# Edge pass: double-buffered row staging by chunk parity, per-chunk loading of the window bases, and a bf16 run penalty

A Trainium2 kernel in raw Bass, reviewed for correctness before it was run.

## The reference

~~~python
import numpy as np
import jax
import jax.numpy as jnp
def _softmax(x, axis=-1):
    return jax.nn.softmax(x, axis=axis)
def _gelu(x):
    return jax.nn.gelu(x, approximate=True)
def _silu(x):
    return jax.nn.silu(x)
def _sigmoid(x):
    return jax.nn.sigmoid(x)
def _layernorm(x, axis=-1, eps=1e-05):
    m = jnp.mean(x, axis=axis, keepdims=True)
    v = jnp.var(x, axis=axis, keepdims=True)
    return (x - m) / jnp.sqrt(v + eps)
def _scatter_add(tgt, idx, src, axis=0):
    return tgt.at[idx].add(src)
def _segment_sum(src, seg, n):
    return jax.ops.segment_sum(src, seg, n)
kernel_name = 'mk_gnn_preln_d1_gnn_r8_719f78'
def setup_inputs(seed: int=0):
    np.random.seed(seed)
    _w = jnp.asarray
    def _rec_inputs():
        import jax
        import jax.numpy as jnp
        _gk = jax.random.key(seed)
        x = -0.000202 + 1 * jax.random.normal(jax.random.fold_in(_gk, 1), (12500, 128), jnp.float32)
        _s = jax.random.randint(jax.random.fold_in(_gk, 2), (100000,), 0, 12500, jnp.int32)
        _d = jax.random.randint(jax.random.fold_in(_gk, 3), (100000,), 0, 12500, jnp.int32)
        _loop = jnp.arange(12500, dtype=jnp.int32)
        src = jnp.concatenate([_s, _d, _loop])
        dst = jnp.concatenate([_d, _s, _loop])
        _o = jnp.argsort(dst, stable=True)
        src = src[_o]
        dst = dst[_o]
        edge_attr_128 = -8.513e-05 + 0.999844 * jax.random.normal(jax.random.fold_in(_gk, 12), (212500, 128), jnp.float32)
        edge_weight1 = jax.random.uniform(jax.random.fold_in(_gk, 13), (212500, 1), jnp.float32, 0.0, 0.999998)
        return (x, src, dst, edge_attr_128, edge_weight1)
    x, src, dst, edge_attr_128, edge_weight1 = _rec_inputs()
    def _L0_gnn_setup():
        import jax, jax.numpy as jnp
        import numpy as np
        import math
        NUM_HEADS = 8
        HEAD_DIM = 16
        SCALE = 1.0 / math.sqrt(HEAD_DIM)
        def _segment_softmax(logits, seg, num):
            m = jax.ops.segment_max(logits, seg, num_segments=num)
            m = jax.lax.stop_gradient(jnp.where(jnp.isfinite(m), m, 0.0))
            e = jnp.exp(logits - m[seg])
            den = jax.ops.segment_sum(e, seg, num_segments=num)
            den = jnp.where(den == 0, 1.0, den)
            return e / den[seg]
        key = jax.random.key(seed)
        ks = jax.random.split(key, 9)
        N, E, F = (6250, 80000, 128)
        node_h = jax.random.normal(ks[0], (N, F), jnp.float32)
        edge_h = jax.random.normal(ks[1], (E, F), jnp.float32)
        distance = jax.random.uniform(ks[2], (E, 1), jnp.float32, minval=0.1, maxval=1.0)
        src = jax.random.randint(ks[3], (E,), 0, N, jnp.int32)
        dst = jax.random.randint(ks[4], (E,), 0, N, jnp.int32)
        def lin(k):
            kw, kb = jax.random.split(k)
            W = jax.random.normal(kw, (F, F), jnp.float32) / math.sqrt(F)
            b = jax.random.normal(kb, (F,), jnp.float32) * 0.02
            return (W, b)
        Wq, bq = lin(ks[5])
        Wk, bk = lin(ks[6])
        Wv, bv = lin(ks[7])
        Wo, bo = lin(ks[8])
        lam = jnp.array(1.0, jnp.float32)
        return dict(node_h=node_h, edge_h=edge_h, distance=distance, Wq=Wq, bq=bq, Wk=Wk, bk=bk, Wv=Wv, bv=bv, Wo=Wo, bo=bo, lam=lam, src=src, dst=dst)
    _L0_gnn_all = _L0_gnn_setup()
    _L0_gnn_in = {k: v for k, v in _L0_gnn_all.items() if k in ('Wq', 'bq', 'Wk', 'bk', 'Wv', 'bv', 'Wo', 'bo', 'lam')}
    del _L0_gnn_all
    return {'x': x, 'src': src, 'dst': dst, 'edge_attr_128': edge_attr_128, 'edge_weight1': edge_weight1, 'L0_gnn_Wq': _L0_gnn_in['Wq'], 'L0_gnn_bq': _L0_gnn_in['bq'], 'L0_gnn_Wk': _L0_gnn_in['Wk'], 'L0_gnn_bk': _L0_gnn_in['bk'], 'L0_gnn_Wv': _L0_gnn_in['Wv'], 'L0_gnn_bv': _L0_gnn_in['bv'], 'L0_gnn_Wo': _L0_gnn_in['Wo'], 'L0_gnn_bo': _L0_gnn_in['bo'], 'L0_gnn_lam': _L0_gnn_in['lam']}
def reference(x, src, dst, edge_attr_128, edge_weight1, L0_gnn_Wq, L0_gnn_bq, L0_gnn_Wk, L0_gnn_bk, L0_gnn_Wv, L0_gnn_bv, L0_gnn_Wo, L0_gnn_bo, L0_gnn_lam):
    import jax
    import jax.numpy as jnp
    def _L0_gnn_ref(node_h, edge_h, distance, Wq, bq, Wk, bk, Wv, bv, Wo, bo, lam, src, dst):
        import jax, jax.numpy as jnp
        import numpy as np
        import math
        NUM_HEADS = 8
        HEAD_DIM = 16
        SCALE = 1.0 / math.sqrt(HEAD_DIM)
        def _segment_softmax(logits, seg, num):
            m = jax.ops.segment_max(logits, seg, num_segments=num)
            m = jax.lax.stop_gradient(jnp.where(jnp.isfinite(m), m, 0.0))
            e = jnp.exp(logits - m[seg])
            den = jax.ops.segment_sum(e, seg, num_segments=num)
            den = jnp.where(den == 0, 1.0, den)
            return e / den[seg]
        N = node_h.shape[0]
        q = (node_h @ Wq.T + bq).reshape(N, NUM_HEADS, HEAD_DIM)
        k = (edge_h @ Wk.T + bk).reshape(-1, NUM_HEADS, HEAD_DIM)
        v = (node_h @ Wv.T + bv).reshape(N, NUM_HEADS, HEAD_DIM)
        qs, qd = (q[src], q[dst])
        in_m = jnp.sum(qs * k, axis=-1)
        out_m = jnp.sum(qd * k, axis=-1)
        diag_m = jnp.sum(qs * qd, axis=-1)
        att = jnp.power(distance, lam)
        score = (_segment_softmax(in_m * SCALE, dst, N) + _segment_softmax(out_m * SCALE, dst, N) + _segment_softmax(diag_m * SCALE, dst, N)) * att
        h = jax.ops.segment_sum(score[..., None] * v[dst], dst, num_segments=N)
        h = h.reshape(N, NUM_HEADS * HEAD_DIM)
        out = h @ Wo.T + bo
        return jax.nn.leaky_relu(out, negative_slope=0.1)
    h = jnp.maximum(_layernorm(x, axis=-1), 0.0)
    x = x + _L0_gnn_ref(h, edge_attr_128, edge_weight1, L0_gnn_Wq, L0_gnn_bq, L0_gnn_Wk, L0_gnn_bk, L0_gnn_Wv, L0_gnn_bv, L0_gnn_Wo, L0_gnn_bo, L0_gnn_lam, src, dst)
    return x
_drawn_inputs = setup_inputs
def setup_inputs(seed=0):
    import zlib
    import numpy as np
    out = dict(_drawn_inputs(seed))
    spreads = {}
    factors = {'L0_gnn_bq': 40.855, 'L0_gnn_bk': 64.0, 'L0_gnn_bv': 3.508, 'L0_gnn_bo': 5.336}
    for name, (base, spread) in spreads.items():
        noise = np.random.default_rng([zlib.crc32(name.encode()), seed]).standard_normal(out[name].shape)
        drawn = base * np.exp(spread * noise) if base else spread * noise
        out[name] = jnp.asarray(drawn.astype(out[name].dtype))
    for name, factor in factors.items():
        out[name] = (out[name] * factor).astype(out[name].dtype)
    return out
~~~

## The kernel before

This version passed the check below.

Parts that the change does not touch are left out, as marked.

~~~python
from contextlib import ExitStack
import concourse.bass as bass
from concourse import mybir
ALU = mybir.AluOpType
ACT = mybir.ActivationFunctionType
AX_X = mybir.AxisListType.X
F32 = mybir.dt.float32
I32 = mybir.dt.int32
BF16 = mybir.dt.bfloat16
P = 128
N, E, F = 12500, 212500, 128
H, D = 8, 16
SCALE = 1.0 / D ** 0.5
EPS = 1e-5
SLOPE = 0.1
NT = -(-N // P)
NPAD = P * NT
HALF = NT // 14
NSTEP = NT // HALF
NCH = -(-E // (P * P))
T = NCH * P
EPAD = P * T
SUP = 16
NSUP = P // SUP
GRP = 4
NG = SUP // GRP
CH = 3 * H
CPS = CH // NSUP
W1 = P + 1
ROW = 3 * CH
BIG = 1e30
NN = NT + 1
NCOL = NCH * NSUP
LB = 11
NB = NN // LB
TINY = 2.0 ** -63
assert NCOL >= NN and NB * LB == NN and NB % 2
def need(eng, sem, n):
    if not isinstance(n, int) or n > 0:
        eng.wait_ge(sem, n)
def gnn_kernel(nc, x, idx, dst_rows, dst_prev, dst_first, ea, dist, wqvT, bqv, wkT, bk, woT, bo, lam, ident_in,
               iota_in, square_in, out):
    q_tab = nc.dram_tensor("q_tab", (NPAD + P, F), F32, kind="Internal").ap()
    near_tab = nc.dram_tensor("near_tab", (3, EPAD), BF16, kind="Internal").ap()
    v_tab = nc.dram_tensor("v_tab", (NPAD, F), F32, kind="Internal").ap()
    state = nc.dram_tensor("state", (EPAD, ROW), F32, kind="Internal").ap()
# ... lines 47 to 51 left out
    with ExitStack() as ctx:
        def sb(name, shape, dt=F32):
            return ctx.enter_context(nc.sbuf_tensor(name, shape, dt))
        def sem(name):
            return ctx.enter_context(nc.semaphore(name))
        ident = sb("ident", [P, P])
        wk_sb = sb("wk_sb", [P, F])
        bk3_sb = sb("bk3_sb", [3, GRP * F], BF16)
        ones3_sb = sb("ones3_sb", [3, P], BF16)
        square_sb = sb("square_sb", [5, P], BF16)
        bases = sb("bases", [1, T], I32)
        first_f = sb("first_f", [P, T])
        nid = sb("nid", [P, NCOL + 1])
        nidh = sb("nidh", [P, NCOL])
        pen = sb("pen", [P, T])
        att = sb("att", [P, T])
        last_i = sb("last_i", [P, NT + 1], I32)
        has = sb("has", [P, NT])
        fix_i = sb("fix_i", [P, 1], I32)
        whole_pen = sb("whole_pen", [P, 1])
        cont_pen = sb("cont_pen", [P, 1])
        node_pass(nc, locals())
        rows = sb("rows", [P, P, ROW])
        edge_pass(nc, locals(), rows)
        finish_runs(nc, locals(), rows)
        out_pass(nc, locals())
def node_pass(nc, env):
    ident, wk_sb, bk3_sb, ones3_sb, square_sb, bases, first_f, nid, nidh = (env[k] for k in (
        "ident", "wk_sb", "bk3_sb", "ones3_sb", "square_sb", "bases", "first_f", "nid", "nidh"))
    pen, att, fix_i, whole_pen, cont_pen = (env[k] for k in ("pen", "att", "fix_i", "whole_pen", "cont_pen"))
    x_v, q_v, v_v, q_tab, dst_rows, dst_prev, dst_first, near_tab = (env[k] for k in (
        "x_v", "q_v", "v_v", "q_tab", "dst_rows", "dst_prev", "dst_first", "near_tab"))
    NLOAD = 9
    with ExitStack() as ctx:
        def sb(name, shape, dt=F32):
            return ctx.enter_context(nc.sbuf_tensor(name, shape, dt))
        def psum(name, shape):
            return ctx.enter_context(nc.psum_tensor(name, shape, F32))
        def sem(name):
            return ctx.enter_context(nc.semaphore(name))
# ... lines 92 to 102 left out
        qv_ps = psum("qv_ps", [P, 8, 2 * F])
        dst_i = sb("dst_i", [P, 2, T], I32)
        dst_f = sb("dst_f", [P, T])
        prev_f = sb("prev_f", [P, T])
# ... lines 107 to 144 left out
        dst_in = sem("dst_in")
        first_in = sem("first_in")
        step = sem("step")
        ln_ready = sem("ln_ready")
# ... lines 149 to 151 left out
        bk_out = sem("bk_out")
        near_ready = sem("near_ready")
        near_out = sem("near_out")
        zeros_ready = sem("zeros_ready")
        block = ctx.enter_context(nc.Block())
        @block.sync
        def _(sp):
            sp.dma_start(dst_i[:, 0, :], dst_rows.rearrange("(p c) i -> p (c i)", p=P)).then_inc(dst_in, 16)
            sp.dma_start(dst_i[:, 1, :], dst_prev).then_inc(dst_in, 16)
            sp.dma_start(first_i[:, :], dst_first.to_broadcast([P, T])).then_inc(first_in, 16)
            sp.dma_start(bases[:, :], dst_first).then_inc(first_in, 16)
            sp.dma_start(ident[:, :], env["ident_in"]).then_inc(consts, 16)
            sp.dma_start(nid[:, :], env["iota_in"]).then_inc(consts, 16)
            sp.dma_start(wqv_sb[:, :], env["wqvT"]).then_inc(consts, 16)
            sp.dma_start(bqv_sb[:, :], env["bqv"].to_broadcast([P, 2 * F])).then_inc(consts, 16)
            sp.dma_start(wk_sb[:, :], env["wkT"]).then_inc(consts, 16)
            sp.dma_start(bk_f[:, :], env["bk"]).then_inc(consts, 16)
            sp.dma_start(square_sb[:, :], env["square_in"]).then_inc(consts, 16)
            sp.dma_start(lam_sb[:, :], env["lam"].to_broadcast([P, 1])).then_inc(consts, 16)
            sp.dma_start(dist_sb[:, :], env["dist"]).then_inc(consts, 16)
            def step_pair(w):
                for b in range(2):
                    k = 2 * w + b
                    need(sp, h_ready, k - 1)
                    sp.dma_start(xs[:, b, :, :], x_v[:, bass.ds(k * HALF * F, HALF * F)]).then_inc(x_in[b], 16)
            def store_pair(w):
                for b in range(2):
                    k = 2 * w + b
                    sp.wait_ge(qv_copied, k + 1)
                    sp.dma_start(q_v[:, bass.ds(k * HALF * F, HALF * F)], qs[:, b, :, :]).then_inc(q_out[b], 16)
                    sp.dma_start(v_v[:, bass.ds(k * HALF * F, HALF * F)], vs[:, b, :, :]).then_inc(q_out[b], 16)
            step_pair(0)
            with sp.Fori(1, NSTEP // 2) as w:
                step_pair(w)
                store_pair(w - 1)
            store_pair(NSTEP // 2 - 1)
            sp.wait_ge(bk_ready, 1)
            for j in range(3):
                for g in range(GRP):
                    sp.dma_start(bk3_sb[j:j + 1, g * F:(g + 1) * F], bk_parts[:, j, :]).then_inc(bk_out, 16)
            sp.wait_ge(zeros_ready, 1)
            sp.dma_start(q_tab[NPAD:NPAD + P, :], zeros[:, :]).then_inc(bk_out, 16)
# ... lines 194 to 197 left out
            sp.wait_ge(near_out, 48)
            sp.wait_ge(bk_out, 16 * (3 * GRP + 1))
            for b in range(2):
                sp.wait_ge(q_out[b], 32 * (NSTEP // 2))
# ... lines 202 to 242 left out
        def _(dve):
            nc.vector.memset(eps_sb[:, :], EPS).then_inc(made, 1)
            nc.vector.memset(ones3_sb[:, :], 1.0).then_inc(made, 1)
            nc.vector.memset(zeros[:, :], 0.0).then_inc(zeros_ready, 1)
            def normalise(k, b):
# ... lines 248 to 262 left out
            def take_qv(k, w, b):
                dve.wait_ge(qv_ready, k + 1)
                need(dve, q_out[b], 32 * w)
                for o, c0 in ((qs, 0), (vs, F)):
                    c = nc.vector.tensor_tensor(o[:, b, :, :], qv_ps[:, 0:HALF, c0:c0 + F],
                                                bqv_sb[:, None, c0:c0 + F].to_broadcast([P, HALF, F]), ALU.add)
                c.then_inc(qv_copied, 1)
            def pair(w):
                for b in range(2):
                    k = 2 * w + b
                    node_stats(k, w, b)
                    normalise(k, b)
                    take_qv(k, w, b)
            dve.wait_ge(first_in, 32)
            nc.vector.tensor_copy(first_f[:, :], first_i[:, :]).then_inc(step, 1)
            dve.wait_ge(consts, 16 * NLOAD)
            nc.vector.tensor_scalar(nidh[:, :], nid[:, 0:NCOL], 0.5, None, ALU.add).then_inc(step, 1)
            dve.wait_ge(dst_in, 32)
            nc.vector.tensor_copy(dst_f[:, :], dst_i[:, 0, :]).then_inc(step, 1)
            nc.vector.tensor_copy(prev_f[:, :], dst_i[:, 1, :]).then_inc(step, 1)
            dve.wait_ge(step, 4)
            nc.vector.tensor_scalar(clipped[:, :], dist_sb[:, :], TINY, None, ALU.max).then_inc(clipped_ready, 1)
            nc.vector.tensor_scalar(lam0[:, :], lam_sb[:, :], 0.0, None, ALU.is_le).then_inc(step, 1)
            nc.vector.tensor_tensor(same[:, :], dst_f[:, :], prev_f[:, :], ALU.is_equal).then_inc(step, 1)
            dve.wait_ge(step, 6)
            nc.vector.tensor_scalar(pen[:, :], same[:, :], -1.0, BIG, ALU.add, ALU.mult).then_inc(step, 1)
            nc.vector.tensor_copy(nfirst[:, 1:2], dst_f[:, 0:1]).then_inc(step, 1)
            dve.wait_ge(step, 8)
            nc.vector.tensor_tensor(prev_f[:, :], dst_f[:, :], nfirst[:, 1:2].to_broadcast([P, T]), ALU.is_equal
                                    ).then_inc(step, 1)
            dve.wait_ge(step, 9)
            nc.vector.tensor_reduce(nfirst[:, 0:1], prev_f[:, :], AX_X, ALU.add).then_inc(step, 1)
            nc.vector.tensor_copy(cont_pen[:, :], pen[:, 0:1]).then_inc(step, 1)
            dve.wait_ge(step, 11)
            nc.vector.tensor_scalar(nfirst[:, 2:3], nfirst[:, 0:1], float(T), -1.0, ALU.is_equal, ALU.add
                                    ).then_inc(step, 1)
            dve.wait_ge(step, 12)
            nc.vector.scalar_tensor_tensor(out=whole_pen[:, :], in0=nfirst[:, 2:3], scalar=BIG, in1=cont_pen[:, :],
                                           op0=ALU.mult, op1=ALU.add).then_inc(step, 1)
            nc.vector.tensor_tensor(nfirst[:, 3:4], nfirst[:, 0:1], nid[:, NCOL:NCOL + 1], ALU.add).then_inc(step, 1)
            dve.wait_ge(step, 14)
            nc.vector.tensor_copy(fix_i[:, :], nfirst[:, 3:4]).then_inc(step, 1)
# ... lines 305 to 317 left out
            nc.vector.tensor_tensor(rel[:, :].rearrange("p (c i) -> p c i", i=P),
                                    dst_f[:, :].rearrange("p (c i) -> p c i", i=P),
                                    dst_f[:, ::P].unsqueeze(2).to_broadcast([P, NCH, P]), ALU.subtract
                                    ).then_inc(step, 1)
            dve.wait_ge(step, 20)
# ... lines 323 to 329 left out
            dve.wait_ge(step, 24)
            nc.vector.tensor_copy(near[:, 0, :], high_i[:, :]).then_inc(near_ready, 1)
            nc.vector.tensor_copy(near[:, 1, :], low_i[:, :]).then_inc(near_ready, 1)
            nc.vector.tensor_scalar(keep[:, :], dist_sb[:, :], TINY, lam0[:, 0:1], ALU.is_ge, ALU.max
                                    ).then_inc(step, 1)
            dve.wait_ge(step, 25)
            dve.wait_ge(power_ready, 1)
            nc.vector.tensor_tensor(att[:, :], power[:, :], keep[:, :], ALU.mult).then_inc(step, 1)
def edge_pass(nc, env, rows):
    ident, wk_sb, bk3_sb, ones3_sb, square_sb, bases, first_f, nid, nidh = (env[k] for k in (
        "ident", "wk_sb", "bk3_sb", "ones3_sb", "square_sb", "bases", "first_f", "nid", "nidh"))
    pen, att, last_i, has = (env[k] for k in ("pen", "att", "last_i", "has"))
    q_tab, idx, ea, state_v, near_tab, dst_rows = (env[k] for k in (
        "q_tab", "idx", "ea", "state_v", "near_tab", "dst_rows"))
    near_v = near_tab.rearrange("j (p t) -> j p t", p=P)
    with ExitStack() as ctx:
        def sb(name, shape, dt=F32):
            return ctx.enter_context(nc.sbuf_tensor(name, shape, dt))
        def psum(name, shape):
            return ctx.enter_context(nc.psum_tensor(name, shape, F32))
        def sem(name):
            return ctx.enter_context(nc.semaphore(name))
        ea_sb = sb("ea_sb", [P, 2, SUP * P])
        idx_sb = sb("idx_sb", [P, 2, SUP], I32)
        near_sb = sb("near_sb", [5, 2, SUP * P], BF16)
        window = sb("window", [P, NG, GRP, F])
        onehot = sb("onehot", [P, 2, GRP * P])
        qpair = sb("qpair", [P, NG, 2, GRP * F])
        prod = sb("prod", [P, 2, 3, GRP * F])
        logits = sb("logits", [P, 2, CH, P])
        staged = sb("staged", [P, CPS, P])
        pen3 = sb("pen3", [P, CPS, W1])
        terms = sb("terms", [P, 4, CPS, W1])
        sums = sb("sums", [P, 3, CPS, W1])
        diffs = sb("diffs", [P, 2, CPS, P])
        shifted = sb("shifted", [P, CPS, P])
        sign_out = sb("sign_out", [P, T], BF16)
        signs = sb("signs", [P, NCOL])
        tile_f = sb("tile_f", [P, NN])
        tile_i = sb("tile_i", [P, NN], I32)
        tile_b = sb("tile_b", [P, 2, LB], I32)
        cnt = sb("cnt", [P, NN])
        last_f = sb("last_f", [P, NN])
        rows_i = ea_sb[:, :, 0:LB * P].bitcast(I32)
        k_ps = psum("k_ps", [P, 2, GRP * F])
        qd_ps = psum("qd_ps", [P, 2, GRP * F])
        sq_ps = psum("sq_ps", [P, 2, GRP * P])
        t_ps = psum("t_ps", [P, 4, P])
        ea_in = [sem("ea_in0"), sem("ea_in1")]
        idx_in = [sem("idx_in0"), sem("idx_in1")]
        near_in = [sem("near_in0"), sem("near_in1")]
        q_in = [sem(f"q_in{g}") for g in range(NG)]
        window_in = [sem(f"window_in{g}") for g in range(NG)]
        squares_ready = sem("squares_ready")
        onehot_ready = sem("onehot_ready")
        k_ready = sem("k_ready")
        qd_ready = sem("qd_ready")
        qd_copied = sem("qd_copied")
        prods_ready = sem("prods_ready")
# ... lines 389 to 397 left out
        sums_ready = sem("sums_ready")
        rows_ready = sem("rows_ready")
        rows_out = sem("rows_out")
        ones_ready = sem("ones_ready")
        pool_turns = sem("pool_turns1")
        signs_ready = sem("signs_ready")
        step = sem("tile_step")
        batch_ready = sem("batch_ready")
        rows_in = [sem("rows_in0"), sem("rows_in1")]
        rows_used = sem("rows_used")
        le_ready = sem("le_ready")
        print("SBUF left", nc.sbuf_bytes_remaining() if callable(nc.sbuf_bytes_remaining) else nc.sbuf_bytes_remaining)
        block = ctx.enter_context(nc.Block())
        def over_chunks(eng, pair):
            for c in range(2):
                pair(c, 0)
                with eng.Fori(1, NSUP // 2) as h:
                    pair(c, h)
            with eng.Fori(2, NCH) as c:
                pair(c, 0)
                with eng.Fori(1, NSUP // 2) as h:
                    pair(c, h)
        def scanned(c, h, b):
            if isinstance(c, int) and isinstance(h, int) and (c - 1) * NSUP + 2 * h + b < 1:
                return None
            return None if isinstance(c, int) and c == 0 else (c - 1) * NSUP + 2 * h + b - 1
        @block.sync
        def _(sp):
            def pair(c, h):
                for b in range(2):
                    u = c * NSUP + 2 * h + b
                    need(sp, prods_ready, NG * (u - 1))
                    sp.dma_start(idx_sb[:, b, :], idx[bass.ds(u, 1), :, :].rearrange("a p n -> (a p) n")
                                 ).then_inc(idx_in[b], 16)
                    sp.dma_start(near_sb[0:3, b, :].rearrange("j (r i) -> j r i", r=SUP),
                                 near_v[:, bass.ds((2 * h + b) * SUP, SUP), bass.ds(c * P, P)]
                                 ).then_inc(near_in[b], 16)
                    sp.dma_start(ea_sb[:, b, :], ea[bass.ds(u, 1), :, :].rearrange("a p n -> (a p) n")
                                 ).then_inc(ea_in[b], 16)
                    for g in range(NG):
                        _, base = nc.values_load_multi_w_load_instructions(
                            bases[0:1, bass.ds(u * SUP + g * GRP, GRP)], engines=(mybir.EngineType.SP,),
                            min_val=0, max_val=N, skip_runtime_bounds_check_because="dst is a node's number")
                        need(sp, prods_ready, NG * (u - 1) + g + 1)
                        for j in range(GRP):
                            sp.dma_start(window[:, g, j, :], q_tab[bass.ds(base[j], P), :]
                                         ).then_inc(window_in[g], 16)
            sp.wait_ge(ones_ready, 1)
            over_chunks(sp, pair)
        @block.gpsimd
        def _(pool):
            def pair(c, h):
                for b in range(2):
                    w = c * (NSUP // 2) + h
                    u = 2 * w + b
                    pool.wait_ge(idx_in[b], 16 * (w + 1))
                    for g in range(NG):
                        need(pool, prods_ready, NG * (u - 1) + g + 1)
                        pool.sem_inc(pool_turns, 1)
                        for j in range(GRP):
                            pool.indirect_dma_start(
                                out=qpair[:, g, 0, j * F:(j + 1) * F], out_offset=None, in_=q_tab,
                                in_offset=bass.IndirectOffsetOnAxis(
                                    ap=idx_sb[:, b, g * GRP + j:g * GRP + j + 1], axis=0)
                            ).then_inc(q_in[g], 16)
            over_chunks(pool, pair)
            def batch(m, b):
                pool.wait_ge(batch_ready, m + 1)
                pool.sem_inc(pool_turns, 1)
                for j in range(LB):
                    pool.indirect_dma_start(out=rows_i[:, b, j * P:(j + 1) * P], out_offset=None, in_=dst_rows,
                                            in_offset=bass.IndirectOffsetOnAxis(ap=tile_b[:, b, j:j + 1], axis=0)
                                            ).then_inc(rows_in[b], 16)
            with pool.Fori(0, NB // 2) as m:
                batch(2 * m, 0)
                batch(2 * m + 1, 1)
            batch(NB - 1, 0)
        @block.tensor
        def _(pe):
# ... lines 477 to 493 left out
            def pick(n, u, g):
                pe.wait_ge(window_in[g], 16 * GRP * (u + 1))
                need(pe, qd_copied, n - 1)
                pe.wait_ge(onehot_ready, n + 1)
# ... lines 498 to 519 left out
            over_chunks(pe, pair)
            with pe.Fori(NCOL - NSUP - 1, NCOL) as v:
                turn(v)
        @block.scalar
        def _(act):
            def pick_mask(n, g):
                act.wait_ge(squares_ready, n + 1)
                need(act, qd_ready, n - 1)
                nc.scalar.activation(onehot[:, g % 2, :], sq_ps[:, g % 2, :], ACT.Relu, bias=1.0, scale=-1.0
                                     ).then_inc(onehot_ready, 1)
            def take_qd(n, u, g):
                act.wait_ge(qd_ready, n + 1)
                need(act, prods_ready, n - NG + 1)
                nc.scalar.copy(qpair[:, g, 1, :], qd_ps[:, g % 2, :]).then_inc(qd_copied, 1)
            def count_tiles(u):
                need(act, signs_ready, u)
                nc.scalar.activation(sign_out[:, :], first_f[:, :], ACT.Sign, bias=nidh[:, bass.ds(u, 1)],
                                     scale=-1.0, accum_out=signs[:, bass.ds(u, 1)]).then_inc(signs_ready, 1)
            def stage(v):
                c, s = v // NSUP, v % NSUP
                act.wait_ge(logits_ready, NG * NSUP * (c + 1))
                nc.scalar.copy(staged[:, :, :],
                               logits[:, bass.ds(c % 2, 1), bass.ds(s * CPS, CPS), :].rearrange(
                                   "p a c i -> p (a c) i")).then_inc(staged_ready, 1)
                nc.scalar.copy(pen3[:, :, 1:W1],
                               pen[:, None, bass.ds(c * P, P)].to_broadcast([P, CPS, P]))
                act.wait_ge(rows_ready, v + 1)
                nc.scalar.copy(terms[:, 1:4, :, 0:1].rearrange("p k c o -> p k (c o)"),
                               rows[:, P - 1, :].rearrange("p (k c) -> p k c", k=3)[:, :, bass.ds(s * CPS, CPS)])
            def take_turned(v):
                act.wait_ge(turned, v + 1)
                nc.scalar.copy(terms[:, 1, :, 1:W1], t_ps[:, 0:CPS, :]).then_inc(terms_ready, 1)
            def exps(v):
                act.wait_ge(diffs_ready, v + 1)
                nc.scalar.activation(terms[:, 0:3:2, :, 1:W1], diffs[:, :, :, :], ACT.Exp, scale=SCALE
                                     ).then_inc(exps_ready, 1)
            def take_sums(v, stored=0):
                s = v % NSUP
                act.wait_ge(sums_ready, v + 1)
                need(act, rows_out, 16 * stored)
                nc.scalar.copy(
                    rows[:, :, :].rearrange("p i (k c) -> p k c i", k=3)[:, :, bass.ds(s * CPS, CPS), :],
                    sums[:, :, :, 1:W1]).then_inc(rows_ready, 1)
            def pair(c, h):
                for b in range(2):
                    u = c * NSUP + 2 * h + b
                    v = scanned(c, h, b)
                    n = NG * u
                    pick_mask(n, 0)
                    pick_mask(n + 1, 1)
                    if v is not None:
                        stage(v)
                    take_qd(n, u, 0)
                    if v is not None:
                        take_turned(v)
                    pick_mask(n + 2, 2)
                    take_qd(n + 1, u, 1)
                    if v is not None:
                        exps(v)
                    pick_mask(n + 3, 3)
                    take_qd(n + 2, u, 2)
                    count_tiles(u)
                    take_qd(n + 3, u, 3)
                    if v is not None:
                        take_sums(v, c - 1 if isinstance(h, int) and b == 1 else 0)
                        if isinstance(h, int) and b == 0:
                            store(c - 2)
            def store(c):
                act.wait_ge(rows_ready, NSUP * (c + 1) + 1)
                act.dma_start(state_v[:, bass.ds(c * P * ROW, P * ROW)],
                              rows[:, :, :].rearrange("p i r -> p (i r)")).then_inc(rows_out, 16)
            def unit(v, stored=0):
                stage(v)
                take_turned(v)
                exps(v)
                take_sums(v, stored)
            act.wait_ge(ones_ready, 3)
            over_chunks(act, pair)
            unit(NCOL - NSUP - 1)
            store(NCH - 2)
            unit(NCOL - NSUP, NCH - 1)
            with act.Fori(NCOL - NSUP + 1, NCOL) as v:
                unit(v)
            store(NCH - 1)
            act.wait_ge(rows_out, 16 * NCH)
        @block.vector
        def _(dve):
            nc.vector.memset(near_sb[:, :, :], 1.0).then_inc(ones_ready, 1)
            nc.vector.memset(rows[:, P - 1, 0:CH], -BIG)
            nc.vector.memset(rows[:, P - 1, CH:ROW], 0.0).then_inc(rows_ready, 1)
            nc.vector.memset(pen3[:, :, 0:1], -BIG).then_inc(ones_ready, 1)
            nc.vector.memset(terms[:, 0, :, 0:1], 0.0).then_inc(ones_ready, 1)
            def products(c, h, b, g):
                u = c * NSUP + 2 * h + b
                n = NG * u + g
                dve.wait_ge(q_in[g], 16 * GRP * (u + 1))
                need(dve, logits_ready, n - 1)
                dve.wait_ge(k_ready, n + 1)
                dve.wait_ge(qd_copied, n + 1)
                nc.vector.tensor_tensor(prod[:, g % 2, 0:2, :],
                                        k_ps[:, g % 2, :].unsqueeze(1).to_broadcast([P, 2, GRP * F]),
                                        qpair[:, g, :, :], ALU.mult)
                nc.vector.tensor_tensor(prod[:, g % 2, 2, :], qpair[:, g, 0, :], qpair[:, g, 1, :], ALU.mult
                                        ).then_inc(prods_ready, 1)
            def logits_of(c, h, b, g):
                dve.wait_ge(prods_ready, NG * (c * NSUP + 2 * h + b) + g + 1)
                if isinstance(h, int) and h + b + g == 0 and (not isinstance(c, int) or c > 1):
                    dve.wait_ge(staged_ready, NSUP * (c - 1))
                o = logits[:, bass.ds(c % 2, 1), :, bass.ds((2 * h + b) * SUP + g * GRP, GRP)].rearrange(
                    "p o (a c) r -> p (o a) r c", a=3)
                nc.vector.tensor_reduce(o, prod[:, g % 2, :, :].rearrange("p a (r c d) -> p a r c d", r=GRP, d=D),
                                        AX_X, ALU.add).then_inc(logits_ready, 1)
            def running_max(v):
                dve.wait_ge(rows_ready, v + 1)
                dve.wait_ge(terms_ready, v + 1)
                nc.vector.tensor_tensor_scan(sums[:, 0, :, :].rearrange("p c i -> p (c i)"),
# ... lines 636 to 671 left out
            over_chunks(dve, pair)
            dve.wait_ge(signs_ready, NCOL)
            nc.vector.tensor_scalar(last_f[:, :], signs[:, 0:NN], 0.5, T // 2 - 1.0, ALU.mult, ALU.add
                                    ).then_inc(step, 1)
# ... lines 676 to 680 left out
            def hand_over(m, b):
                nc.vector.tensor_copy(tile_b[:, b, :], tile_i[:, bass.ds(m * LB, LB)]).then_inc(batch_ready, 1)
            hand_over(0, 0)
            hand_over(1, 1)
# ... lines 685 to 688 left out
            def count(m, b, done):
# ... lines 690 to 694 left out
                dve.wait_ge(le_ready, m + 1)
                nc.vector.tensor_reduce(cnt[:, bass.ds(m * LB, LB)], le, AX_X, ALU.add).then_inc(rows_used, 1)
            def two_counts(m):
                for b in range(2):
                    count(2 * m + b, b, 16 * LB * (m + 1))
                    hand_over(2 * m + b + 2, b)
            dve.wait_ge(logits_ready, NG * NCOL)
            two_counts(0)
            with dve.Fori(1, NB // 2 - 1) as m:
# ... lines 704 to 714 left out
def finish_runs(nc, env, rows):
    ident, fix_i, whole_pen, cont_pen, state = (env[k] for k in (
        "ident", "fix_i", "whole_pen", "cont_pen", "state"))
    with ExitStack() as ctx:
        def sb(name, shape, dt=F32):
            return ctx.enter_context(nc.sbuf_tensor(name, shape, dt))
        def psum(name, shape):
            return ctx.enter_context(nc.psum_tensor(name, shape, F32))
        def sem(name):
            return ctx.enter_context(nc.semaphore(name))
# ... lines 725 to 754 left out
        def _(pool):
            pool.indirect_dma_start(out=fix[:, :, :].rearrange("p k c -> p (k c)"), out_offset=None, in_=state,
                                    in_offset=bass.IndirectOffsetOnAxis(ap=fix_i[:, 0:1], axis=0)
                                    ).then_inc(fix_in, 16)
            pool.wait_ge(fixed_ready, 1)
            pool.indirect_dma_start(out=state, out_offset=bass.IndirectOffsetOnAxis(ap=fix_i[:, 0:1], axis=0),
                                    in_=fixed[:, :, :].rearrange("p k c -> p (k c)"), in_offset=None
                                    ).then_inc(fix_out, 16)
            pool.wait_ge(fix_out, 16)
        @block.tensor
        def _(pe):
            for k in range(3):
                nc.tensor.transpose(ends_ps[0:CH, 0, k, :], rows[:, P - 1, k * CH:(k + 1) * CH], ident[:, :])
            pe.wait_ge(pens_ready, 2)
            nc.tensor.transpose(ends_ps[0:CH, 1, 0, :], pens[:, 0, :], ident[:, :])
            nc.tensor.transpose(ends_ps[0:CH, 1, 1, :], pens[:, 1, :], ident[:, :]).then_inc(ends_turned, 1)
            pe.wait_ge(carry_ready, 3)
            for k in range(3):
                t = nc.tensor.transpose(carry_ps[:, k, 0:CH], carry_t[:, k, :], ident[0:CH, 0:CH])
            t.then_inc(carry_turned, 1)
        @block.scalar
        def _(act):
# ... lines 777 to 781 left out
        def _(dve):
            nc.vector.tensor_copy(pens[:, 0, :], whole_pen[:, 0:1].to_broadcast([P, CH])).then_inc(pens_ready, 1)
            nc.vector.tensor_copy(pens[:, 1, :], cont_pen[:, 0:1].to_broadcast([P, CH])).then_inc(pens_ready, 1)
            nc.vector.memset(open_[:, 0, 0:1], -BIG)
            nc.vector.memset(open_[:, 1:3, 0:1], 0.0)
            dve.wait_ge(ends_turned, 1)
            nc.vector.tensor_copy(ends[:, 0:3, :], ends_ps[0:CH, 0, 0:3, :])
            nc.vector.tensor_copy(ends[:, 3:5, :], ends_ps[0:CH, 1, 0:2, :]).then_inc(dve_step, 1)
            dve.wait_ge(dve_step, 1)
            nc.vector.tensor_tensor_scan(open_[:, 0, 1:W1], ends[:, 3, :], ends[:, 0, :], -BIG, ALU.add, ALU.max
                                         ).then_inc(dve_step, 1)
            dve.wait_ge(dve_step, 2)
# ... lines 794 to 829 left out
def out_pass(nc, env):
    ident, last_i, has, state, x_v, v_v, out_v = (env[k] for k in (
        "ident", "last_i", "has", "state", "x_v", "v_v", "out_v"))
    with ExitStack() as ctx:
        def sb(name, shape, dt=F32):
            return ctx.enter_context(nc.sbuf_tensor(name, shape, dt))
        def psum(name, shape):
            return ctx.enter_context(nc.psum_tensor(name, shape, F32))
        def sem(name):
            return ctx.enter_context(nc.semaphore(name))
# ... lines 840 to 872 left out
        def _(sp):
            def load(w):
                for b in range(2):
                    k = 2 * w + b
                    need(sp, res_ready, k - 1)
                    sp.dma_start(xs[:, b, :, :], x_v[:, bass.ds(k * HALF * F, HALF * F)]).then_inc(in_sem[b], 16)
                    sp.dma_start(vs[:, b, :, :], v_v[:, bass.ds(k * HALF * F, HALF * F)]).then_inc(in_sem[b], 16)
            sp.dma_start(wo_sb[:, :], env["woT"]).then_inc(wo_in, 16)
            sp.dma_start(bo_sb[:, :], env["bo"].to_broadcast([P, F])).then_inc(wo_in, 16)
            load(0)
            with sp.Fori(1, NSTEP // 2) as w:
# ... lines 884 to 918 left out
        def _(act):
# ... lines 920 to 922 left out
            def store(k, b):
                act.wait_ge(res_ready, k + 1)
                act.dma_start(out_v[:, bass.ds(k * HALF * F, HALF * F)], res[:, b, :, :]).then_inc(res_out[b], 16)
            copy(0, 0)
            copy(1, 1)
# ... lines 928 to 937 left out
        def _(dve):
# ... lines 939 to 961 left out
            def finish(k, w, b):
                dve.wait_ge(z_ready, k + 1)
                nc.vector.tensor_tensor(z[:, :, :], z_ps[:, b, 0:HALF, :],
                                        bo_sb[:, None, :].to_broadcast([P, HALF, F]), ALU.add).then_inc(z_step, 1)
                dve.wait_ge(z_step, k + 1)
                nc.vector.scalar_tensor_tensor(out=y[:, :, :], in0=z[:, :, :], scalar=SLOPE, in1=z[:, :, :],
# ... lines 968 to 991 left out
def kernel(**inputs):
    import ml_dtypes
    import numpy as np
    import concourse.bacc as bacc
    from concourse.bass_utils import run_bass_kernel_spmd
    def padded(a, rows, value):
        tail = np.full((rows - a.shape[0],) + a.shape[1:], value, a.dtype)
        return np.concatenate([a, tail])
    g = {k: np.asarray(v) for k, v in inputs.items()}
    src = padded(g["src"], EPAD, 0)
    dst = padded(g["dst"], EPAD, N)
    before = np.concatenate([np.full(1, -1, dst.dtype), dst[:-1]])
    one, at = np.ones(P, np.int64), np.arange(P)
    def by_tile(a):
        return a.reshape(NSUP, SUP, NCH, P).transpose(2, 0, 3, 1).reshape(NCH * NSUP, P, SUP)
    ea = padded(g["edge_attr_128"], EPAD, 0).reshape(NSUP, SUP, NCH, P, F).transpose(2, 0, 4, 1, 3)
    arrays = {
        "x": padded(g["x"], NPAD, 0),
        "idx": by_tile(src),
        "dst_rows": dst.reshape(P * NCH, P),
        "dst_prev": before.reshape(P, T),
        "dst_first": dst[::P].reshape(P, NCH).T.reshape(1, NCH * P),
        "ea": ea.reshape(NCH * NSUP, F, SUP * P),
        "dist": padded(g["edge_weight1"], EPAD, 1).reshape(P, T),
        "wqvT": np.concatenate([g["L0_gnn_Wq"].T, g["L0_gnn_Wv"].T], axis=1),
        "bqv": np.concatenate([g["L0_gnn_bq"], g["L0_gnn_bv"]]).reshape(1, 2 * F),
        "wkT": g["L0_gnn_Wk"].T,
        "bk": g["L0_gnn_bk"].reshape(1, F),
        "woT": g["L0_gnn_Wo"].T,
        "bo": g["L0_gnn_bo"].reshape(1, F),
        "lam": g["L0_gnn_lam"].reshape(1, 1),
        "ident": np.eye(P, dtype=np.float32),
        "iota": np.concatenate([np.arange(P)[:, None] * NT + np.arange(-1, NCOL - 1)[None, :],
                                np.arange(P)[:, None] * T - 1], axis=1).astype(np.float32),
        "square": np.stack([one, one, -2 * one * at, at * at // 256 * 256, at * at % 256]).astype(ml_dtypes.bfloat16),
# ... lines 1027 to 1029 left out
    for name, a in arrays.items():
        a = np.ascontiguousarray(a)
        feeds[f"in_{name}"] = a
        args.append(nc.dram_tensor(f"in_{name}", a.shape, mybir.dt.from_np(a.dtype), kind="ExternalInput").ap())
    args.append(nc.dram_tensor("out_0", (NPAD, F), F32, kind="ExternalOutput").ap())
# ... lines 1035 to 1038 left out
~~~

## The change

The scan results of each chunk of edges are collected in `rows` and stored to DRAM. `rows` gets a second slot chosen by chunk parity, so the scalar engine can fill one chunk while the previous chunk is still being stored. To pay for the space, the window bases are no longer held whole: they are fetched one chunk ahead into a two-slot buffer. The run penalty `pen` becomes bf16, with `BIG` moved to a power of two so that it stays exact.

~~~diff
--- before.py
+++ after.py
@@ -27,9 +27,9 @@
 CH = 3 * H
 CPS = CH // NSUP
 W1 = P + 1
 ROW = 3 * CH
-BIG = 1e30
+BIG = 2.0 ** 100
 NN = NT + 1
 NCOL = NCH * NSUP
 LB = 11
 NB = NN // LB
@@ -58,27 +58,26 @@
         wk_sb = sb("wk_sb", [P, F])
         bk3_sb = sb("bk3_sb", [3, GRP * F], BF16)
         ones3_sb = sb("ones3_sb", [3, P], BF16)
         square_sb = sb("square_sb", [5, P], BF16)
-        bases = sb("bases", [1, T], I32)
         first_f = sb("first_f", [P, T])
         nid = sb("nid", [P, NCOL + 1])
         nidh = sb("nidh", [P, NCOL])
-        pen = sb("pen", [P, T])
+        pen = sb("pen", [P, T], BF16)
         att = sb("att", [P, T])
         last_i = sb("last_i", [P, NT + 1], I32)
         has = sb("has", [P, NT])
         fix_i = sb("fix_i", [P, 1], I32)
         whole_pen = sb("whole_pen", [P, 1])
         cont_pen = sb("cont_pen", [P, 1])
         node_pass(nc, locals())
-        rows = sb("rows", [P, P, ROW])
+        rows = sb("rows", [P, 2, P, ROW])
         edge_pass(nc, locals(), rows)
         finish_runs(nc, locals(), rows)
         out_pass(nc, locals())
 def node_pass(nc, env):
-    ident, wk_sb, bk3_sb, ones3_sb, square_sb, bases, first_f, nid, nidh = (env[k] for k in (
-        "ident", "wk_sb", "bk3_sb", "ones3_sb", "square_sb", "bases", "first_f", "nid", "nidh"))
+    ident, wk_sb, bk3_sb, ones3_sb, square_sb, first_f, nid, nidh = (env[k] for k in (
+        "ident", "wk_sb", "bk3_sb", "ones3_sb", "square_sb", "first_f", "nid", "nidh"))
     pen, att, fix_i, whole_pen, cont_pen = (env[k] for k in ("pen", "att", "fix_i", "whole_pen", "cont_pen"))
     x_v, q_v, v_v, q_tab, dst_rows, dst_prev, dst_first, near_tab = (env[k] for k in (
         "x_v", "q_v", "v_v", "q_tab", "dst_rows", "dst_prev", "dst_first", "near_tab"))
     NLOAD = 9
@@ -157,10 +156,9 @@
         @block.sync
         def _(sp):
             sp.dma_start(dst_i[:, 0, :], dst_rows.rearrange("(p c) i -> p (c i)", p=P)).then_inc(dst_in, 16)
             sp.dma_start(dst_i[:, 1, :], dst_prev).then_inc(dst_in, 16)
-            sp.dma_start(first_i[:, :], dst_first.to_broadcast([P, T])).then_inc(first_in, 16)
-            sp.dma_start(bases[:, :], dst_first).then_inc(first_in, 16)
+            sp.dma_start(first_i[:, :], dst_first[:, 0:T].to_broadcast([P, T])).then_inc(first_in, 16)
             sp.dma_start(ident[:, :], env["ident_in"]).then_inc(consts, 16)
             sp.dma_start(nid[:, :], env["iota_in"]).then_inc(consts, 16)
             sp.dma_start(wqv_sb[:, :], env["wqvT"]).then_inc(consts, 16)
             sp.dma_start(bqv_sb[:, :], env["bqv"].to_broadcast([P, 2 * F])).then_inc(consts, 16)
@@ -272,9 +270,9 @@
                     k = 2 * w + b
                     node_stats(k, w, b)
                     normalise(k, b)
                     take_qv(k, w, b)
-            dve.wait_ge(first_in, 32)
+            dve.wait_ge(first_in, 16)
             nc.vector.tensor_copy(first_f[:, :], first_i[:, :]).then_inc(step, 1)
             dve.wait_ge(consts, 16 * NLOAD)
             nc.vector.tensor_scalar(nidh[:, :], nid[:, 0:NCOL], 0.5, None, ALU.add).then_inc(step, 1)
             dve.wait_ge(dst_in, 32)
@@ -335,13 +333,14 @@
             dve.wait_ge(step, 25)
             dve.wait_ge(power_ready, 1)
             nc.vector.tensor_tensor(att[:, :], power[:, :], keep[:, :], ALU.mult).then_inc(step, 1)
 def edge_pass(nc, env, rows):
-    ident, wk_sb, bk3_sb, ones3_sb, square_sb, bases, first_f, nid, nidh = (env[k] for k in (
-        "ident", "wk_sb", "bk3_sb", "ones3_sb", "square_sb", "bases", "first_f", "nid", "nidh"))
+    ident, wk_sb, bk3_sb, ones3_sb, square_sb, first_f, nid, nidh = (env[k] for k in (
+        "ident", "wk_sb", "bk3_sb", "ones3_sb", "square_sb", "first_f", "nid", "nidh"))
     pen, att, last_i, has = (env[k] for k in ("pen", "att", "last_i", "has"))
     q_tab, idx, ea, state_v, near_tab, dst_rows = (env[k] for k in (
         "q_tab", "idx", "ea", "state_v", "near_tab", "dst_rows"))
+    dst_first = env["dst_first"]
     near_v = near_tab.rearrange("j (p t) -> j p t", p=P)
     with ExitStack() as ctx:
         def sb(name, shape, dt=F32):
             return ctx.enter_context(nc.sbuf_tensor(name, shape, dt))
@@ -349,8 +348,9 @@
             return ctx.enter_context(nc.psum_tensor(name, shape, F32))
         def sem(name):
             return ctx.enter_context(nc.semaphore(name))
         ea_sb = sb("ea_sb", [P, 2, SUP * P])
+        bases = sb("bases", [1, 2, P], I32)
         idx_sb = sb("idx_sb", [P, 2, SUP], I32)
         near_sb = sb("near_sb", [5, 2, SUP * P], BF16)
         window = sb("window", [P, NG, GRP, F])
         onehot = sb("onehot", [P, 2, GRP * P])
@@ -375,8 +375,9 @@
         qd_ps = psum("qd_ps", [P, 2, GRP * F])
         sq_ps = psum("sq_ps", [P, 2, GRP * P])
         t_ps = psum("t_ps", [P, 4, P])
         ea_in = [sem("ea_in0"), sem("ea_in1")]
+        bases_in = sem("bases_in")
         idx_in = [sem("idx_in0"), sem("idx_in1")]
         near_in = [sem("near_in0"), sem("near_in1")]
         q_in = [sem(f"q_in{g}") for g in range(NG)]
         window_in = [sem(f"window_in{g}") for g in range(NG)]
@@ -408,13 +409,13 @@
         le_ready = sem("le_ready")
         print("SBUF left", nc.sbuf_bytes_remaining() if callable(nc.sbuf_bytes_remaining) else nc.sbuf_bytes_remaining)
         block = ctx.enter_context(nc.Block())
         def over_chunks(eng, pair):
-            for c in range(2):
+            for c in range(3):
                 pair(c, 0)
                 with eng.Fori(1, NSUP // 2) as h:
                     pair(c, h)
-            with eng.Fori(2, NCH) as c:
+            with eng.Fori(3, NCH) as c:
                 pair(c, 0)
                 with eng.Fori(1, NSUP // 2) as h:
                     pair(c, h)
         def scanned(c, h, b):
@@ -422,9 +423,16 @@
                 return None
             return None if isinstance(c, int) and c == 0 else (c - 1) * NSUP + 2 * h + b - 1
         @block.sync
         def _(sp):
+            def load_bases(c):
+                sp.dma_start(bases[0:1, bass.ds(c % 2, 1), :].rearrange("p a n -> p (a n)"),
+                             dst_first[:, bass.ds(c * P, P)]).then_inc(bases_in, 16)
             def pair(c, h):
+                if isinstance(h, int):
+                    sp.wait_ge(bases_in, 16 * (c + 1))
+                    if not isinstance(c, int) or c > 0:
+                        load_bases(c + 1)
                 for b in range(2):
                     u = c * NSUP + 2 * h + b
                     need(sp, prods_ready, NG * (u - 1))
                     sp.dma_start(idx_sb[:, b, :], idx[bass.ds(u, 1), :, :].rearrange("a p n -> (a p) n")
@@ -435,16 +443,21 @@
                     sp.dma_start(ea_sb[:, b, :], ea[bass.ds(u, 1), :, :].rearrange("a p n -> (a p) n")
                                  ).then_inc(ea_in[b], 16)
                     for g in range(NG):
                         _, base = nc.values_load_multi_w_load_instructions(
-                            bases[0:1, bass.ds(u * SUP + g * GRP, GRP)], engines=(mybir.EngineType.SP,),
+                            bases[0:1, bass.ds(c % 2, 1), bass.ds((2 * h + b) * SUP + g * GRP, GRP)].rearrange(
+                                "p a n -> p (a n)"), engines=(mybir.EngineType.SP,),
                             min_val=0, max_val=N, skip_runtime_bounds_check_because="dst is a node's number")
                         need(sp, prods_ready, NG * (u - 1) + g + 1)
                         for j in range(GRP):
                             sp.dma_start(window[:, g, j, :], q_tab[bass.ds(base[j], P), :]
                                          ).then_inc(window_in[g], 16)
             sp.wait_ge(ones_ready, 1)
+            load_bases(0)
+            sp.wait_ge(bases_in, 16)
+            load_bases(1)
             over_chunks(sp, pair)
+            sp.wait_ge(bases_in, 16 * (NCH + 1))
         @block.gpsimd
         def _(pool):
             def pair(c, h):
                 for b in range(2):
@@ -544,22 +557,23 @@
                 nc.scalar.copy(pen3[:, :, 1:W1],
                                pen[:, None, bass.ds(c * P, P)].to_broadcast([P, CPS, P]))
                 act.wait_ge(rows_ready, v + 1)
                 nc.scalar.copy(terms[:, 1:4, :, 0:1].rearrange("p k c o -> p k (c o)"),
-                               rows[:, P - 1, :].rearrange("p (k c) -> p k c", k=3)[:, :, bass.ds(s * CPS, CPS)])
+                               rows[:, bass.ds((c + 1) % 2, 1), P - 1, :].rearrange("p a (k c) -> p (a k) c", k=3)[
+                                   :, :, bass.ds(s * CPS, CPS)])
             def take_turned(v):
                 act.wait_ge(turned, v + 1)
                 nc.scalar.copy(terms[:, 1, :, 1:W1], t_ps[:, 0:CPS, :]).then_inc(terms_ready, 1)
             def exps(v):
                 act.wait_ge(diffs_ready, v + 1)
                 nc.scalar.activation(terms[:, 0:3:2, :, 1:W1], diffs[:, :, :, :], ACT.Exp, scale=SCALE
                                      ).then_inc(exps_ready, 1)
-            def take_sums(v, stored=0):
-                s = v % NSUP
+            def take_sums(v):
+                c, s = v // NSUP, v % NSUP
                 act.wait_ge(sums_ready, v + 1)
-                need(act, rows_out, 16 * stored)
                 nc.scalar.copy(
-                    rows[:, :, :].rearrange("p i (k c) -> p k c i", k=3)[:, :, bass.ds(s * CPS, CPS), :],
+                    rows[:, bass.ds(c % 2, 1), :, :].rearrange("p a i (k c) -> p (a k) c i", k=3)[
+                        :, :, bass.ds(s * CPS, CPS), :],
                     sums[:, :, :, 1:W1]).then_inc(rows_ready, 1)
             def pair(c, h):
                 for b in range(2):
                     u = c * NSUP + 2 * h + b
@@ -580,34 +594,35 @@
                     take_qd(n + 2, u, 2)
                     count_tiles(u)
                     take_qd(n + 3, u, 3)
                     if v is not None:
-                        take_sums(v, c - 1 if isinstance(h, int) and b == 1 else 0)
+                        take_sums(v)
                         if isinstance(h, int) and b == 0:
                             store(c - 2)
             def store(c):
                 act.wait_ge(rows_ready, NSUP * (c + 1) + 1)
+                need(act, rows_out, 16 * c)
                 act.dma_start(state_v[:, bass.ds(c * P * ROW, P * ROW)],
-                              rows[:, :, :].rearrange("p i r -> p (i r)")).then_inc(rows_out, 16)
-            def unit(v, stored=0):
+                              rows[:, bass.ds(c % 2, 1), :, :].rearrange("p a i r -> p (a i r)")
+                              ).then_inc(rows_out, 16)
+            def unit(v):
                 stage(v)
                 take_turned(v)
                 exps(v)
-                take_sums(v, stored)
+                take_sums(v)
             act.wait_ge(ones_ready, 3)
             over_chunks(act, pair)
             unit(NCOL - NSUP - 1)
             store(NCH - 2)
-            unit(NCOL - NSUP, NCH - 1)
-            with act.Fori(NCOL - NSUP + 1, NCOL) as v:
+            with act.Fori(NCOL - NSUP, NCOL) as v:
                 unit(v)
             store(NCH - 1)
             act.wait_ge(rows_out, 16 * NCH)
         @block.vector
         def _(dve):
             nc.vector.memset(near_sb[:, :, :], 1.0).then_inc(ones_ready, 1)
-            nc.vector.memset(rows[:, P - 1, 0:CH], -BIG)
-            nc.vector.memset(rows[:, P - 1, CH:ROW], 0.0).then_inc(rows_ready, 1)
+            nc.vector.memset(rows[:, 1, P - 1, 0:CH], -BIG)
+            nc.vector.memset(rows[:, 1, P - 1, CH:ROW], 0.0).then_inc(rows_ready, 1)
             nc.vector.memset(pen3[:, :, 0:1], -BIG).then_inc(ones_ready, 1)
             nc.vector.memset(terms[:, 0, :, 0:1], 0.0).then_inc(ones_ready, 1)
             def products(c, h, b, g):
                 u = c * NSUP + 2 * h + b
@@ -763,9 +778,9 @@
             pool.wait_ge(fix_out, 16)
         @block.tensor
         def _(pe):
             for k in range(3):
-                nc.tensor.transpose(ends_ps[0:CH, 0, k, :], rows[:, P - 1, k * CH:(k + 1) * CH], ident[:, :])
+                nc.tensor.transpose(ends_ps[0:CH, 0, k, :], rows[:, (NCH - 1) % 2, P - 1, k * CH:(k + 1) * CH], ident[:, :])
             pe.wait_ge(pens_ready, 2)
             nc.tensor.transpose(ends_ps[0:CH, 1, 0, :], pens[:, 0, :], ident[:, :])
             nc.tensor.transpose(ends_ps[0:CH, 1, 1, :], pens[:, 1, :], ident[:, :]).then_inc(ends_turned, 1)
             pe.wait_ge(carry_ready, 3)
@@ -1009,9 +1024,9 @@
         "x": padded(g["x"], NPAD, 0),
         "idx": by_tile(src),
         "dst_rows": dst.reshape(P * NCH, P),
         "dst_prev": before.reshape(P, T),
-        "dst_first": dst[::P].reshape(P, NCH).T.reshape(1, NCH * P),
+        "dst_first": padded(dst[::P].reshape(P, NCH).T.reshape(NCH * P), (NCH + 2) * P, N).reshape(1, (NCH + 2) * P),
         "ea": ea.reshape(NCH * NSUP, F, SUP * P),
         "dist": padded(g["edge_weight1"], EPAD, 1).reshape(P, T),
         "wqvT": np.concatenate([g["L0_gnn_Wq"].T, g["L0_gnn_Wv"].T], axis=1),
         "bqv": np.concatenate([g["L0_gnn_bq"], g["L0_gnn_bv"]]).reshape(1, 2 * F),
~~~

## The check

The check is the build for the chip, then a run in the instruction-level simulator with its race detector on. The run must end, and the outputs must be finite and agree with the reference within bounds. The ways it can end:

A. it passes
B. a data race: two accesses to the same memory (SBUF, PSUM or DRAM) that nothing orders, a PSUM bank conflict among them
C. a semaphore race: a wait that different increments can meet, or an increment or clear that is not ordered with a wait and can change what the wait sees
D. deadlock or hang: instructions wait on each other for ever, whether the build finds the cycle, the simulator stops, or the run times out
E. NaN or inf turns up in an output or on the way
F. wrong values: finite, but they differ from the reference by more than the check allows
G. a read of memory that was never written or still holds another tile's data, or an access out of bounds
H. the build refuses the kernel: no space, an operand or instruction that the hardware rules do not allow, or a check of the builder such as low-precision accumulation
I. the chip stops the program with an error

## The review, before the run

Constants: NCH=13, NSUP=8, NCOL=104, T=1664, ROW=72.

**Space.** `rows` grows from 36864 to 73728 bytes per partition.
- With 32-byte rounding the outer tensors take about 20992, `rows` 73728 and the visible edge-pass tensors about 115360, so about 210080 in all.
- The Trainium skill's SBUF page gives about 208 KiB usable (212992), so roughly 2.9 KB is left.
- The smaller `bases` saves 5632 bytes and the bf16 `pen` 3328; both are needed, and both are there.
- The later passes keep the larger `rows` but have about 118 KB for themselves.

**`rows` slots.** Chunk c writes slot `c % 2`. `stage` reads the previous chunk's end at `(c + 1) % 2`.
- For chunk 0 that is slot 1, which is where the memsets of `rows[:, 1, P - 1, ...]` now go.
- `rows_ready` is 1 + v after `take_sums(v-1)`, so `wait_ge(rows_ready, v + 1)` covers the carry read.
- `finish_runs` reads slot (13-1)%2 = 0, the slot of chunk 12.

**Reuse while a store is in flight.** `store(k)` follows `take_sums(8k+7)` and first waits `need(act, rows_out, 16 * c)`, so stores 0..k-1 have finished. Only then does chunk k+1 overwrite the slot of chunk k-1.
- Chunk 2 in slot 0: `store(1)` waits for 16, then `take_sums(16)` runs.
- Tail: `unit(95)`, then `store(11)` waits for `rows_ready` 97 (96+1) and `rows_out` 176. Chunk 12 follows, and `store(12)` waits for 105 and 192. The final wait is 208 = 13 stores.
- At most one store is in flight, so `rows_out` is unambiguous.

**Peeling.** With `range(3)`, `store(0)` has a Python zero and `need` drops the wait. Symbolic c starts at 3, so its first value is 16. For integer c=2, `logits_of` still takes its `c > 1` branch and waits for 8. All engines share `over_chunks`, so trip counts agree.

**`bases_in`.** Load 0, wait 16, load 1. `pair(c,0)` waits 16(c+1), then issues load c+1 for c from 1 to 12.
- There are 14 loads, which matches the last wait, `16 * (NCH + 1)` = 224.
- From chunk 1 on, each wait covers every load issued so far. The wait of 16 at chunk 0 was already met before load 1 was issued. No other increment can stand in.
- Load c+1 overwrites the slot of chunk c-1. Its only readers are SP register loads earlier in SP's program, whose values SP has already used as DMA addresses. That ordering rests on SP executing those loads in order, with no semaphore.

**Indices and bounds.** The old index u*16+4g+j equals c*128+(2h+b)*16+4g+j, which is the new slot plus offset. The last load reads elements 1664..1791 of 1920. The padded chunk is never used as a base. `first_i` takes exactly `0:T`, and its single DMA matches the visible wait, now 16.

**Access patterns.** Some of the new rearranges merge a size-one dimension whose stride does not fit, as `logits[...]"p a c i -> p (a c) i"` already did. Two new forms are a dynamic slice of an already dynamic view of `rows`, and DMAs whose SBUF side has a register offset (`load_bases`, `store`). These are the least familiar to the builder. The skill's DMA page does say that entry 0 of the DGE table is the SBUF base, so the mechanism exists.

**Numerics.** `pen` is 0 or -2^100, both exact in bf16. Sums of two penalties reach 2^101 in fp32, so nothing approaches overflow. `cont_pen` and `pen3` convert to fp32 on copy. No reduction accumulates in bf16.

**Least trust:** `load_bases` inside the loop, for its register-offset SBUF destination and for overwriting a slot guarded only by SP's program order. The counts and slots close everywhere else.

Chances: A 0.79, B 0.06, C 0.02, D 0.02, E 0.01, F 0.03, G 0.01, H 0.05, I 0.01.

Forecast: A.

## The result

The version passed the check.

## An earlier try

An earlier version of this change failed with a semaphore race:

~~~text
SemaphoreRace: Activation (I-8995) waits for semaphore $160 rows_out >= 16, which can be met by Activation (I-5979) (incremented it to 16) and also by Activation (I-6327) (incremented it to 32): on hardware the wait may pass after either.
~~~

From that version to this one:

~~~diff
--- before.py
+++ after.py
@@ -561,22 +561,21 @@
                                rows[:, bass.ds((c + 1) % 2, 1), P - 1, :].rearrange("p a (k c) -> p (a k) c", k=3)[
                                    :, :, bass.ds(s * CPS, CPS)])
             def take_turned(v):
                 act.wait_ge(turned, v + 1)
                 nc.scalar.copy(terms[:, 1, :, 1:W1], t_ps[:, 0:CPS, :]).then_inc(terms_ready, 1)
             def exps(v):
                 act.wait_ge(diffs_ready, v + 1)
                 nc.scalar.activation(terms[:, 0:3:2, :, 1:W1], diffs[:, :, :, :], ACT.Exp, scale=SCALE
                                      ).then_inc(exps_ready, 1)
-            def take_sums(v, stored=0):
+            def take_sums(v):
                 c, s = v // NSUP, v % NSUP
                 act.wait_ge(sums_ready, v + 1)
-                need(act, rows_out, 16 * stored)
                 nc.scalar.copy(
                     rows[:, bass.ds(c % 2, 1), :, :].rearrange("p a i (k c) -> p (a k) c i", k=3)[
                         :, :, bass.ds(s * CPS, CPS), :],
                     sums[:, :, :, 1:W1]).then_inc(rows_ready, 1)
             def pair(c, h):
                 for b in range(2):
                     u = c * NSUP + 2 * h + b
                     v = scanned(c, h, b)
                     n = NG * u
@@ -590,38 +589,37 @@
                     pick_mask(n + 2, 2)
                     take_qd(n + 1, u, 1)
                     if v is not None:
                         exps(v)
                     pick_mask(n + 3, 3)
                     take_qd(n + 2, u, 2)
                     count_tiles(u)
                     take_qd(n + 3, u, 3)
                     if v is not None:
-                        first = isinstance(h, int) and b == 1 and not isinstance(c, int)
-                        take_sums(v, c - 2 if first and (not isinstance(c, int) or c > 2) else 0)
+                        take_sums(v)
                         if isinstance(h, int) and b == 0:
                             store(c - 2)
             def store(c):
                 act.wait_ge(rows_ready, NSUP * (c + 1) + 1)
+                need(act, rows_out, 16 * c)
                 act.dma_start(state_v[:, bass.ds(c * P * ROW, P * ROW)],
                               rows[:, bass.ds(c % 2, 1), :, :].rearrange("p a i r -> p (a i r)")
                               ).then_inc(rows_out, 16)
-            def unit(v, stored=0):
+            def unit(v):
                 stage(v)
                 take_turned(v)
                 exps(v)
-                take_sums(v, stored)
+                take_sums(v)
             act.wait_ge(ones_ready, 3)
             over_chunks(act, pair)
             unit(NCOL - NSUP - 1)
             store(NCH - 2)
-            unit(NCOL - NSUP, NCH - 2)
-            with act.Fori(NCOL - NSUP + 1, NCOL) as v:
+            with act.Fori(NCOL - NSUP, NCOL) as v:
                 unit(v)
             store(NCH - 1)
             act.wait_ge(rows_out, 16 * NCH)
         @block.vector
         def _(dve):
             nc.vector.memset(near_sb[:, :, :], 1.0).then_inc(ones_ready, 1)
             nc.vector.memset(rows[:, 1, P - 1, 0:CH], -BIG)
             nc.vector.memset(rows[:, 1, P - 1, CH:ROW], 0.0).then_inc(rows_ready, 1)
             nc.vector.memset(pen3[:, :, 0:1], -BIG).then_inc(ones_ready, 1)
~~~

## Which parts matter

Each of these was run through the same check:

- the change without its part at lines 416 to 447 (from `with eng.Fori(2, NCH) as c:`) of the kernel before: was refused by the build ("IndexError: For AP AP { tensor: Py(0x7f34fab1e020), offset: Int(0), ap: BoxedI64Pairs([[256, 1], [128, 2], [1, 128]]), const_val: None, runtime_checks: RuntimeChecks(None), dep_tracking_offset: None }, index DynSlice(start=0, size=4, step=1), with start_max=0, for dimension 1 is out of range [0, 2). This range may be overly conservative - you can refine it with nc.s_assert_within/ge/le() /   line 425, in edge_pass: @block.sync /   line 447, in _: over_chunks(sp, pair)")

## Why

**Row slots and `rows_out`.** This is the place that an earlier try decides. Both versions use two slots and share one semaphore among all stores; they differ in where the wait stands.

In the earlier version the wait on `rows_out` was in `take_sums`, for 16 times the argument `c - 2`, and `store` had none. In `pair(2, 0)`, b = 0 takes v = 7 and issues `store(0)`. On the first trip of the chunk loop, c = 3, b = 0 takes v = 15 and issues `store(1)`. Then b = 1 waits for `rows_out >= 16`. Both stores may be in flight there, and the tool named two possible setters: one that "incremented it to 16" and one that "incremented it to 32". The Trainium skill's page on DMA bandwidth and descriptors explains why this is real: up to 16 engines add to the count independently, so a later DMA can fill an earlier one's count. The tail call `unit(NCOL - NSUP, NCH - 2)` had the same form, since it waited for 176 with 12 stores issued.

In the present version `need(act, rows_out, 16 * c)` stands before the `dma_start`. When store c waits, only stores 0..c-1 have been issued, and 16c is their full count. No partial mix can meet it.

The same line protects the slot. Chunk c+1 reuses the slot of chunk c-1, and its first `take_sums` comes after `store(c)` in Activation's order, so after store c-1 has landed. No cycle arises, because every awaited store is earlier in that same order. With the line removed, chunk 2 could overwrite slot 0 while `store(0)` reads it (not run).

**Carry row.** Chunk 0 reads its carry from slot `(c + 1) % 2` = 1, and the memsets write `rows[:, 1, P - 1, ...]`. Left at slot 0, the first carry would have been read from bytes that nothing had yet written through `rows` (not run). `finish_runs` reads `(NCH - 1) % 2` = 0, the slot of chunk 12.

**Bases.** `load_bases(0)`, a wait for 16, then `load_bases(1)`: the wait in the middle gives the value 16 only one possible setter. From chunk 1 on, `sp.wait_ge(bases_in, 16 * (c + 1))` covers all c+1 loads issued so far, and load c+1 follows it. That makes 14 loads and a last wait of 224. The final load starts at element 1664, past the old end of `dst_first`; the padding to `(NCH + 2) * P` = 1920 keeps it in bounds.

The run without the part at lines 416 to 447 was refused: the old index takes size 4 on a dimension with the range [0, 2). It shows that the new shape `[1, 2, P]` needs the new indexing. It does not test the load order or the peeling.

**Peeling.** `range(3)` makes `store(0)` a Python zero, for which `need` emits nothing. The first symbolic wait is 16. Whether two peeled chunks would also pass was not run.

**Numbers.** `pen` holds 0 or -2^100, both exact in bf16. Whether 1e30, rounded to bf16, would have passed was not run.

**Space.** The build accepted the doubled `rows`; the bytes left over are not printed above. Whether the version would fit without the smaller `bases` and `pen` was not run.

## On a chip

The pass leaves open whether SP's register loads from `bases` are always finished when `load_bases(c + 1)` overwrites that slot, since no semaphore separates them, but SP's program order, in which each loaded value has already served as the address of a `window` DMA; this rests on the code, and no run on a chip is shown. For `rows_out`, the skill's page on DMA bandwidth and descriptors supports that the full count of 16 per store means the data has landed.

## The review in hindsight

The forecast was right. The deciding step was the paragraph on slot reuse, which placed `need(act, rows_out, 16 * c)` before each store, counted the tail (176 before `store(11)`, 192 before `store(12)`, 208 at the end) and concluded: "At most one store is in flight, so `rows_out` is unambiguous." The earlier try failed on exactly this property: its wait came after a second store had been issued.

The count of 14 base loads against the last wait of 224 also closed the new semaphore `bases_in`, and the review took the case of chunk 0, where load 1 may already be in flight, separately.

Least trust went to `load_bases`, whose overwrite no semaphore guards. That was a fair remark, and the check raised nothing there. No real flaw shows in the steps that carried the forecast.

## What to carry to other kernels

When one slot becomes two, look again at each wait on the store's semaphore: if a second store has been issued with no wait for the first before it, both can meet a later wait for the first. Wait for all earlier stores before issuing the next one, or give each DMA in flight its own semaphore, as the skill's DMA page advises; either way, check that the wait also comes before the slot is written again. Count the issued DMAs at each wait, in the first symbolic trip and in the tail as well as in the steady loop. When a buffer changes shape, check every index into it: here the old index on the new shape was refused by the build.
